# A change to a kernel

A Trainium2 kernel in raw Bass. Each change is traced through the code before it is run; then its result is given, and at the end why.

## The inputs

The reference program's inputs, by name, type and shape:

~~~text
x: float32 [4, 256, 256]
ctx_2048: float32 [4, 256, 256]
mask_Bx1xS2_ff0: float32 [4, 1, 256]
mask_BxSxS2_ff0: float32 [4, 256, 256]
L0_attn_Wq: float32 [256, 3072]
L0_attn_Wkv_a: float32 [256, 128]
L0_attn_kv_norm_w: float32 [64]
L0_attn_Wkv_b: float32 [64, 4096]
L0_attn_Wo: float32 [2048, 256]
L0_ffn_W: float32 [256, 256]
L0_ffn_gate_w: float32 [8, 256]
L0_ffn_A: float32 [8, 16, 256]
L0_ffn_B: float32 [8, 256, 16]
L1_attn_Wq: float32 [256, 2048]
L1_attn_Wk: float32 [256, 128]
L1_attn_Wv: float32 [256, 128]
L1_attn_Wo: float32 [2048, 256]
L1_xattn_Wq: float32 [256, 256]
L1_xattn_bq: float32 [256]
L1_xattn_Wkv: float32 [256, 512]
L1_xattn_bkv: float32 [512]
L1_xattn_Wp: float32 [256, 256]
L1_xattn_bp: float32 [256]
L1_ffn_lut: float32 [16]
L1_ffn_gate_idx: int32 [688, 256]
L1_ffn_up_idx: int32 [688, 256]
L1_ffn_down_idx: int32 [256, 688]
L2_attn_pre_norm_w: float32 [256]
L2_attn_w_a: float32 [256, 256]
L2_attn_w_i: float32 [256, 256]
L2_attn_w_v: float32 [256, 256]
L2_attn_out_proj_w: float32 [256, 256]
L2_attn_decay_bias: float32 [256]
L2_attn_ffn_norm_w: float32 [256]
L2_attn_w_gate_up: float32 [256, 2048]
L2_attn_w_down: float32 [1024, 256]
L2_xattn_w: float32 [256]
L2_xattn_u: float32 [256]
L2_ffn_gate_w: float32 [1024, 256]
L2_ffn_gate_b: float32 [1024]
L2_ffn_val_w: float32 [1024, 256]
L2_ffn_val_b: float32 [1024]
L2_ffn_out_w: float32 [256, 1024]
L2_ffn_out_b: float32 [256]
L3_attn_w_qkv: float32 [256, 768]
L3_attn_b_qkv: float32 [768]
L3_attn_w_out: float32 [256, 256]
L3_attn_b_out: float32 [256]
L3_xattn_wq: float32 [256, 256]
L3_xattn_bq: float32 [256]
L3_xattn_wk: float32 [256, 256]
L3_xattn_bk: float32 [256]
L3_xattn_wv: float32 [256, 256]
L3_xattn_bv: float32 [256]
L3_xattn_wo: float32 [256, 256]
L3_xattn_bo: float32 [256]
L3_ffn_W1: float32 [7, 256, 256]
L3_ffn_Wg: float32 [7, 256, 256]
L3_ffn_W2: float32 [7, 256, 256]
L3_ffn_Ws1: float32 [256, 256]
L3_ffn_Wsg: float32 [256, 256]
L3_ffn_Ws2: float32 [256, 256]
L3_ffn_gate_w: float32 [256, 7]
L3_ffn_gate_b: float32 [7]
L3_ffn_biases: float32 [7]
~~~

## The kernel

This version passes the check below. Parts that the changes do not touch are left out, as marked.

~~~python
import math
import numpy as np
import concourse.bass as bass
from concourse import mybir
from concourse.alu_op_type import AluOpType as ALU
ACT = mybir.ActivationFunctionType
AX = mybir.AxisListType
F32 = mybir.dt.float32
BF16 = mybir.dt.bfloat16
F16 = mybir.dt.float16
I16 = mybir.dt.int16
U8 = mybir.dt.uint8
I32 = mybir.dt.int32
U32 = mybir.dt.uint32
P = 128
NB, S, D = 4, 256, 256
TB = S // P
NT = NB * TB
CB = TB * D
KH = D // P
# ... lines 21 to 25 left out
HR = ROPE // 2
# ... lines 27 to 34 left out
CHUNK = 64
# ... lines 36 to 44 left out
    def up(self, *key):
        self.n += self.step
        if key:
            self.at[key] = self.n
        return self.sem, self.step
    def all(self, *key):
        self.at[key] = self.n
    def now(self):
        return self.sem, self.n
# ... lines 54 to 65 left out
        if asked and all(x is MEET for x in asked.values()):
# ... lines 67 to 77 left out
def products(t, out, pairs, start=True, stop=True):
    n = len(pairs)
    for i, (lhs_t, rhs) in enumerate(pairs):
        ins = t.matmul(out, lhs_t, rhs, start=start and i == 0, stop=stop and i == n - 1)
    return ins
def turns(t, ident, moves):
    for out, src in moves:
        ins = t.transpose(out, src, ident[0:src.shape[0], 0:src.shape[0]])
# ... lines 86 to 89 left out
    def take(self, cols, dt=F32):
        words = cols if dt in (F32, I32, U32) else -(-cols // 2)
        r = self.region[:, self.at:self.at + words]
        self.at += words
        assert self.at <= self.region.shape[1], (self.at, self.region.shape)
        return r if dt == F32 else r.bitcast(dt)
# ... lines 96 to 99 left out
def build(nc, d, out):
# ... lines 101 to 105 left out
    pair = [nc.alloc_psum_tensor(f"banks{i}{i + 1}", [P, 1024], F32) for i in (0, 2, 4)]
    rest_ = [nc.alloc_psum_tensor(f"bank{i}", [P, 512], F32) for i in range(6, 8)]
    banks = [Bank(x[:, c * 512:(c + 1) * 512]) for x in pair for c in range(2)] + [Bank(x) for x in rest_]
# ... lines 109 to 116 left out
    id_f = sb("identity", P)
# ... lines 118 to 121 left out
    xt = sb("normed_t", KH * NB * S)
    tiny = sb("tiny", 256)
# ... lines 124 to 126 left out
    big_b = sb("big_b", 4096)
# ... lines 128 to 132 left out
    def x_of(b):
        return x[:, b * CB:(b + 1) * CB]
# ... lines 135 to 137 left out
    W = {}
# ... lines 139 to 192 left out
        up = loaded[n].up if n in loaded else None
# ... lines 194 to 259 left out
    ts, vs, as_, gs = signal("tensor_steps"), signal("vector_steps"), signal("scalar_steps"), signal("gpsimd_steps")
    normed_v, normed_a = signal("normed_by_vector"), signal("normed_by_scalar")
    turned, xt_v, xt_a = signal("normed_turned"), signal("normed_t_by_vector"), signal("normed_t_by_scalar")
# ... lines 263 to 282 left out
            g.tensor_tensor(nm[:, c], nm[:, c], rs[:, c], ALU.mult).then_inc(*gs.up(s, "scale", b))
    def copied_t(b, src, half=False):
        return (xt.rearrange("p (k c) -> p k c", k=KH)[:, :, b * S:(b + 1) * S],
                src[:, 0:KH * S].rearrange("p (k c) -> p k c", k=KH))
# ... lines 287 to 292 left out
    def norm_vector(s, nf, bank_of=None, batches=range(NB)):
# ... lines 294 to 300 left out
    def norm_scalar(s, nf, bank_of=None, batches=range(NB), both=False):
        for b in batches:
            a.wait_ge(*(yield gs, s, "scale", b))
            for i in range(2 * b + (not both), 2 * b + 2):
                ins = a.activation(nf[:, i * D:(i + 1) * D], x[:, i * D:(i + 1) * D], ACT.Identity,
                                   scale=rs[:, i:i + 1], bias=nm[:, i:i + 1])
# ... lines 307 to 309 left out
    def token_turns(ps, src, ident):
        return turns(t, ident, [(ps[:, k * S + i * P:k * S + (i + 1) * P], src[:, i * D + k * P:i * D + (k + 1) * P])
                                for i in range(TB) for k in range(KH)])
    def norm_tensor(s, nf, bank_of, batches=range(NB), by_scalar=False):
# ... lines 314 to 337 left out
        for _ in range(n):
# ... lines 339 to 371 left out
        for _ in range(n):
# ... lines 373 to 389 left out
    class Attention:
        def __init__(self, s, dt, dv, scale, causal, outs=None, q_cols=0, depth=2, turned_in=None):
            w, st = Cut(work), Cut(small)
# ... lines 393 to 412 left out
        _, b, p, m = unit(n)
# ... lines 414 to 423 left out
        _, b, p, m = unit(n)
# ... lines 425 to 473 left out
    def exponentials_scalar(A, n, src_of=score_bank):
        k = n % 2
        for hh in range(2):
# ... lines 477 to 482 left out
            for i in range(TB):
                c = slice(A.ko[i], A.ko[i] + A.kw[i])
                ins = a.activation(e[:, c], src[:, c], ACT.Exp, bias=A.mx[k][:, 2 * hh + i:2 * hh + i + 1], scale=A.scale,
                                   accum_out=A.ls[k][:, 2 * hh + i:2 * hh + i + 1])
# ... lines 487 to 543 left out
    def l0_attention():
# ... lines 545 to 552 left out
        ssq, krs = tiny[:, 32:40], tiny[:, 40:48]
        nf = big_a[:, 0:NB * CB]
# ... lines 555 to 566 left out
        def tensor():
# ... lines 568 to 603 left out
            for n in range(UNITS + 8):
                if 0 <= n - 6 < UNITS:
                    yield from heads_tensor(A, n - 6, head_moves(n - 6))
                if n < UNITS and n % 2 == 0:
                    gg, b, _, m = unit(n)
                    for i in range(TB):
                        bank, empty = A.next_bank(("q", m, i), (vs, s, "rope2", m, i))
# ... lines 611 to 614 left out
                if 0 <= n - 2 < UNITS:
                    u = n - 2
                    _, b, p, m = unit(u)
                    bank, empty = A.next_bank(("qt", u), (q_t_v if u % 2 else q_t_a, s, u))
# ... lines 619 to 643 left out
        def vector():
# ... lines 645 to 647 left out
            for b in range(NB):
# ... lines 649 to 651 left out
                x1, x2 = kv[b][:, :, 64:96], kv[b][:, :, 96:128]
# ... lines 653 to 664 left out
            for n in range(UNITS + 8):
# ... lines 666 to 670 left out
                if n < UNITS and n % 2 == 0:
                    _, b, _, m = unit(n)
                    q = qb[b % 2].rearrange("p (t h c) -> p t h c", t=TB, h=HG)
                    for i in range(TB):
                        v.wait_ge(*(yield q_lora, s, m, i))
                        bank = A.bank01["q", m, i]
                        x1 = bank.f[:, 256:384].rearrange("p (h c) -> p h c", c=HR)
# ... lines 678 to 702 left out
        def scalar():
            yield from norm_scalar(s, nf, low)
            for b in range(NB):
                a.wait_ge(*(yield ts, s, "kv", b))
                for i in range(TB):
                    ins = a.activation(work[:, (b * 2 + i) * 64:(b * 2 + i + 1) * 64], kv[b][:, i, 0:LORA], ACT.Square,
                                       accum_out=ssq[:, 2 * b + i:2 * b + i + 1])
# ... lines 710 to 829 left out
    def l0_cross():
        s = "l0x"
        nf = big_a[:, 0:NB * CB]
# ... lines 833 to 835 left out
        largest, scale, f, by_f = tiny[:, 32:33], tiny[:, 33:34], tiny[:, 34:35], tiny[:, 35:36]
# ... lines 837 to 974 left out
        nf = big_a[:, 0:NB * CB]
# ... lines 976 to 1064 left out
    def l1_attention():
# ... lines 1066 to 1068 left out
        nf, c2 = big_a[:, 0:NB * CB], Cut(big_a, NB * CB)
# ... lines 1070 to 1079 left out
        def tensor():
# ... lines 1081 to 1095 left out
            for n in range(UNITS + 6):
                if 0 <= n - 4 < UNITS:
                    yield from heads_tensor(A, n - 4, head_moves(n - 4))
                if n < UNITS and n % 2 == 0:
                    gg, b, _, m = unit(n)
                    for hp in range(HG // 2):
                        bank, empty = A.next_bank(("q", m, hp), (q_lora, s, m, hp))
# ... lines 1103 to 1126 left out
                if n in (33, 35, 37):
                    b = (n - 33) // 2
                    bank, empty = A.next_bank(("xt", b), (xt_a, "l1x", b))
# ... lines 1130 to 1204 left out
    def l1_cross():
# ... lines 1206 to 1215 left out
        nf = l1x_nf
# ... lines 1217 to 1258 left out
        def tensor():
# ... lines 1260 to 1272 left out
            for n in range(N + 14):
# ... lines 1274 to 1298 left out
                if (i := ended_at(n - 12)) is not None:
# ... lines 1300 to 1302 left out
                    products(t, out_bank(i)[:, 0:D], [(ot[i % 2][:, j * P:(j + 1) * P], wp[j]) for j in range(KH)]).then_inc(*out_made.up(s, i))
# ... lines 1304 to 1306 left out
        def vector():
# ... lines 1308 to 1350 left out
            for n in range(N + 14):
# ... lines 1352 to 1365 left out
                if (i := ended_at(n - 13)) is not None:
                    v.wait_ge(*(yield gs, s, "bias", i))
# ... lines 1368 to 1377 left out
        def scalar():
            for i in range(NT):
                a.activation(key_slots(i)[:, :, :, 3, :], id_f.rearrange("p (r e c) -> p r e c", r=H // 2, e=2)[:, :, :, 0:1].broadcast_to([P, H // 2, 2, HD]),
                             ACT.Identity, scale=0.0).then_inc(*as_.up())
# ... lines 1382 to 1384 left out
            for b in range(NB):
                for n in range(3):
# ... lines 1387 to 1390 left out
                    for i in range(TB):
                        a.copy(key_slots(b * TB + i)[:, :, :, n, :], pairs(kr[b % 2] if n else kv[b % 2], i)).then_inc(*as_.up())
                    as_.all(s, "part", b, n)
                as_.all(s, "split", b)
                if b == 1:
                    a.wait_ge(*(yield vs, s, "value_scale"))
                    for k in range(KH):
                        a.activation(v16[k], vtf[:, k * 1024:(k + 1) * 1024], ACT.Identity, scale=rv[:, k:k + 1]).then_inc(*as_.up(s, "rounded", k))
# ... lines 1399 to 1403 left out
            for k in range(KH):
                a.activation(wp[k], wp[k], ACT.Identity, scale=sv[:, k:k + 1]).then_inc(*as_.up(s, "weights"))
            yield MEET
            for n in range(N + 11):
# ... lines 1408 to 1412 left out
                if n < N:
# ... lines 1414 to 1416 left out
                    a.activation(eb[n % 6].bitcast(U8), wide[n % 3], ACT.Exp, bias=mx[:, n:n + 1], scale=sq[:, n:n + 1],
                                 accum_out=ls[:, n:n + 1]).then_inc(*exped.up(s, n))
                if (i := ended_at(n - 10)) is not None:
# ... lines 1420 to 1422 left out
                    a.copy(ot[i % 2], out_bank(i)[:, D:2 * D]).then_inc(*o_t_a.up(s, i))
            yield MEET
        def gpsimd():
            yield from norm_gpsimd(s, [3])
            for b in range(NB):
                for n in range(2):
                    g.wait_ge(*(yield as_, s, "part", b, n))
                    if n == 0 and b >= 2:
                        g.wait_ge(*(yield as_, s, "split", b - 2))
                    for i in range(TB):
                        g.tensor_tensor(pairs(kr[b % 2], i), pairs(kr[b % 2] if n else kv[b % 2], i), key_slots(b * TB + i)[:, :, :, n, :], ALU.subtract).then_inc(*gs.up())
# ... lines 1434 to 1441 left out
            for n in range(N):
# ... lines 1443 to 1447 left out
                if n % H == 4:
                    x_i = x[:, n // H * D:(n // H + 1) * D]
                    g.tensor_tensor(x_i, x_i, W["bp4"], ALU.add).then_inc(*gs.up(s, "bias", n // H))
# ... lines 1451 to 1481 left out
    class Gated:
        def __init__(self, s, per, groups, gates, ups, pieces, hid, down, batch, turned, emptied):
            self.s, self.per, self.groups, self.n = s, per, groups, per * groups
            self.gates, self.ups, self.pieces, self.hid, self.down = gates, ups, pieces, hid, down
            self.batch, self.turned, self.emptied = batch, turned, emptied
# ... lines 1487 to 1489 left out
    def of_batch(b, k):
        return xt[:, k * NB * S + b * S:k * NB * S + (b + 1) * S]
    def gated_tensor(F, between):
        for q in range(F.n + 1):
            if q < F.n:
                g = q // F.per
                b = F.batch(g)
                if q % F.per == 0:
                    t.wait_ge(*(yield F.turned(b)))
                if q >= 3:
                    t.wait_ge(*(yield gated_, F.s, q - 3))
                for c, w_ in enumerate(F.gates(q)):
                    ins = products(t, banks[q % 3 * 2].f[0:w_(0).shape[1], c * S:(c + 1) * S], [(w_(k), of_batch(b, k)) for k in range(KH)])
                ins.then_inc(*hid_gate.up(F.s, q))
                for c, w_ in enumerate(F.ups(q)):
                    ins = products(t, banks[q % 3 * 2 + 1].f[0:w_(0).shape[1], c * S:(c + 1) * S], [(w_(k), of_batch(b, k)) for k in range(KH)])
                ins.then_inc(*hid_up.up(F.s, q))
            if q and q % F.per == 0:
# ... lines 1508 to 1511 left out
                for i in range(TB):
                    ins = products(t, banks[6 + g % 2].f[:, i * D:(i + 1) * D],
                                   [(hid[r, j * S + i * P:j * S + (i + 1) * P], w_) for j, (r, w_) in enumerate(F.down(g))])
# ... lines 1515 to 1544 left out
    gam = tiny[:, 100:106]
    def ternary_vector():
        tmp = work[:, 2048:4096]
        v.wait_ge(*(yield ternary_in, "all"))
        for n, src in enumerate((W["wg8"][:, 0:2048], W["wg8"][:, 2048:4096], W["wo8"])):
            gm, dst = gam[:, 2 * n:2 * n + 2], W["tn8"][n]
            v.tensor_reduce(gm[:, 0:1], src, AX.X, ALU.add, apply_absolute_value=True).then_inc(*vs.up(TERNARY, "sums", n))
# ... lines 1552 to 1560 left out
            v.tensor_scalar(tmp, tmp, MAGIC, 1.0, ALU.subtract, ALU.min).then_inc(*vs.up())
# ... lines 1562 to 1565 left out
    def ternary_gpsimd(n):
        g.wait_ge(*(yield vs, TERNARY, "sums", n))
        g.partition_all_reduce(gam[:, 2 * n:2 * n + 1], gam[:, 2 * n:2 * n + 1], P, bass.bass_isa.ReduceOp.add).then_inc(*gs.up(TERNARY, "mean", n))
    REC = "l2a"
    rec_nf, rec_hn = big_a[:, 0:NB * CB], big_a[:, NB * CB:]
    rec_var, rec_r = tiny[:, 32:40], tiny[:, 40:48]
    def rec_gpsimd(b):
        c = slice(b * TB, (b + 1) * TB)
        yield from norm_gpsimd(REC, [b])
        g.tensor_tensor(rec_var[:, c], rs[:, c], rs[:, c], ALU.mult).then_inc(*gs.up())
        g.wait_ge(*gs.now())
        g.tensor_tensor(rec_var[:, c], rec_var[:, c], mv.rearrange("p (t k) -> p k t", k=2)[:, 1, c], ALU.mult).then_inc(*gs.up())
        g.wait_ge(*gs.now())
        rsqrt_gpsimd(rec_r[:, c], rec_var[:, c], 1.0, 1e-6).then_inc(*gs.up(REC, "r", b))
    def rec_scaled_vector(part, b, r, weight):
        for i in range(b * TB, (b + 1) * TB):
            c_ = slice(i * D, (i + 1) * D)
            ins = v.scalar_tensor_tensor(rec_hn[:, c_], rec_nf[:, c_], r[:, i:i + 1], weight, ALU.mult, ALU.mult)
        ins.then_inc(*vs.up(REC, part, b))
    def rec_vector(b):
        v.wait_ge(*(yield gs, REC, "r", b))
        v.wait_ge(*(yield normed_v, REC, b))
# ... lines 1588 to 1601 stand in the diff
        s = "l1f"
        wgu = lut_w[:, 0:2 * KH * INTER].rearrange("p (k c) -> p k c", k=KH)
        wd = lut_w[:, 2 * KH * INTER:]
        nf = big_a[:, 0:NB * CB]
        TAIL = 64
        FULL = INTER - TAIL
        blocks = [slice(j * P, min(FULL, (j + 1) * P)) for j in range(NJ1 - 1)]
        last = blocks[-1].stop - blocks[-1].start
        upper = slice(P - TAIL, P)
        def weight(at, r):
            return lambda k: wgu[:, k, at + r.start:at + r.stop]
        def gates(q):
            own = [weight(0, r) for r in blocks] + [weight(0, slice(FULL, FULL + 2 * TAIL))]
            return own[q % 3 * 2:q % 3 * 2 + 2]
        def ups(q):
            return [weight(INTER + TAIL, r) for r in blocks[q % 3 * 2:q % 3 * 2 + 2]]
        def pieces(q):
            return BOTH if q % 3 < 2 else [(slice(0, S), slice(0, last), slice(0, last)), (slice(S, 2 * S), slice(0, TAIL), upper)]
        def down(g):
            return [(slice(0, r.stop - r.start), wd[0:r.stop - r.start, j * D:(j + 1) * D]) for j, r in enumerate(blocks)] + \
                   [(upper, wd[upper, (NJ1 - 1) * D:])]
        F = Gated(s, NJ1 // 2, NB, gates, ups, pieces, [big_b[:, i * NJ1 * S:(i + 1) * NJ1 * S] for i in range(2)], down, lambda g: g,
                  lambda b: (xt_a, s, b), lambda g: (xt_a, REC, "rec", g - 2) if g >= 2 else (xt_a, s, g + 2))
        def tensor():
            def later(q):
                if q == 0:
                    yield from norm_tensor(s, nf, high, [3], by_scalar=True)
                if q in (6, 9, 12):
                    yield from rec_turn_tensor("rec", q // 3 - 2)
            yield from gated_tensor(F, later)
            yield MEET
        def vector():
# ... lines 1634 to 1637 left out
            def ternary(q):
                if q in (5, 8, 11):
                    yield from norm_vector(REC, rec_nf, None, [q // 3 - 1])
# ... lines 1641 to 1646 left out
        def scalar():
            def later(q):
                if q in (5, 8, 11):
                    yield from norm_scalar(REC, rec_nf, None, [q // 3 - 1])
                if q in (7, 10, 13):
                    yield from rec_turn_scalar("rec", q // 3 - 2)
            yield from norm_scalar(s, nf, None, [3], both=True)
            yield from turned_scalar(s, 3, high)
            yield from gated_scalar(F, later)
            yield MEET
        def gpsimd():
            yield from norm_gpsimd(s, [3])
            for n in range(3):
                yield from ternary_gpsimd(n)
                yield from rec_gpsimd(n)
            yield MEET
        def sync():
            load_ternary()
            load(6)
            yield MEET
        return tensor, vector, scalar, gpsimd, sync
    def l2_attention():
        s = "l2a"
# ... lines 1670 to 1680 stand in the diff
        F = Gated(s, NI, NB, lambda q: weights(0, q), lambda q: weights(FFN2, q), lambda q: BOTH,
# ... lines 1682 to 1712 stand in the diff
                for i in range(TB):
# ... lines 1714 to 1727 stand in the diff
                if q in (8, 16):
                    yield from turned_vector("l2x", q // 4 - 2, high)
            v.wait_ge(*(yield loaded[6], "all"))
# ... lines 1731 to 1788 stand in the diff
            def later(q):
                if q in (6, 10, 14):
                    yield from norm_scalar("l2x", nf, None, [q // 4 - 1])
                if q == 12:
# ... lines 1793 to 1840 stand in the diff
            yield from rec_gpsimd(3)
            g.memset(mask01, 1.0).then_inc(*gs.up())
# ... lines 1843 to 1858 stand in the diff
            load(7)
            yield MEET
        return tensor, vector, scalar, gpsimd, sync
    def l2_cross():
        s = "l2x"
        BIG = -1.0e38
        nf = big_a[:, 0:NB * CB]
        c = Cut(arena_a)
        buf = [[*(c.take(KH * (S + 1)) for _ in range(3)), *(c.take(512) for _ in range(6))] for _ in range(2)]
        c = Cut(big_b)
        rest = [[work[:, 512 * (b + 1):512 * (b + 2)], c.take(512), c.take(512)] for b in range(NB)]
        wseg = work[:, 0:512]
        def seg(r):
            return r.rearrange("p (k t) -> p k t", k=KH)
        def prev(r):
            return seg(r)[:, :, 0:S]
        def nxt(r):
            return seg(r)[:, :, 1:S + 1]
        def keys(b):
            return seg(xt)[:, :, b * S:(b + 1) * S]
        def values(b):
            return seg(ctx_t)[:, :, b * S:(b + 1) * S]
        def tensor():
            yield from norm_tensor(s, nf, high, [3])
            for b in range(NB):
                t.wait_ge(*(yield vs, s, "y", b))
                turns(t, id_f, [(banks[2 + b].f[:, i * D + k * P:i * D + (k + 1) * P], rest[b][1][:, k * S + i * P:k * S + (i + 1) * P])
                                for i in range(TB) for k in range(KH)]).then_inc(*ts.up(s, "y", b))
            yield MEET
        def vector():
# ... lines 1889 to 1892 left out
            vs.all(s, "decay")
            v.wait_ge(*(yield gs, s, "starts"))
            for n in range(NB + 2):
                if n == 1:
                    yield from norm_vector(s, nf, None, [3])
                if 0 <= n - 1 < NB:
                    b = n - 1
                    on, pn, qn, no, ea, e1, a2, e2, ev = buf[b % 2]
# ... lines 1901 to 1918 left out
                if n < NB:
                    b = n
                    on, pn, qn, no, ea, e1, a2, e2, ev = buf[b % 2]
# ... lines 1922 to 1925 left out
                        v.tensor_tensor_scan(nxt(on)[:, k], seg(wseg)[:, k], kt[:, k], BIG, ALU.add, ALU.max).then_inc(*vs.up(s, "on", b, k))
# ... lines 1927 to 1929 left out
                    v.tensor_tensor(seg(e2), kt, nxt(on), ALU.subtract).then_inc(*vs.up(s, "e2", b))
                    v.wait_ge(*vs.now())
                    v.tensor_tensor(seg(ea), prev(on), seg(no), ALU.subtract).then_inc(*vs.up(s, "ea", b))
                if 0 <= n - 1 < NB:
                    b = n - 1
                    d2, d3, d4 = rest[b]
                    v.wait_ge(*(yield as_, s, "inverse", b))
# ... lines 1937 to 1944 left out
        def scalar():
            yield from norm_scalar(s, nf, None, [3])
            for n in range(NB + 1):
                if n == 2:
                    yield from turned_scalar(s, 3, high)
                if n:
# ... lines 1951 to 1954 left out
                    a.activation(d2, d4, ACT.Ln).then_inc(*as_.up())
                    a.wait_ge(*as_.now())
                    a.activation(d2, d2, ACT.Exp, scale=-1.0).then_inc(*as_.up(s, "inverse", b))
                if n < NB:
                    b = n
                    on, pn, qn, no, ea, e1, a2, e2, ev = buf[b % 2]
                    a.wait_ge(*(yield vs, s, "e2", b))
                    a.activation(e2, e2, ACT.Exp).then_inc(*as_.up(s, "e2", b))
                    a.wait_ge(*(yield gs, s, "a2", b))
                    a.activation(a2, a2, ACT.Exp).then_inc(*as_.up(s, "a2", b))
                    a.wait_ge(*(yield vs, s, "ea", b))
                    a.activation(ea, ea, ACT.Exp).then_inc(*as_.up(s, "ea", b))
                    a.wait_ge(*(yield gs, s, "e1", b))
                    for k in range(KH):
                        a.activation(seg(e1)[:, k], seg(e1)[:, k], ACT.Exp, bias=W["wu7"][:, KH + k:KH + k + 1]).then_inc(*as_.up(s, "e1", b, k))
# ... lines 1970 to 1972 left out
        def gpsimd():
            g.memset(wseg, 0.0).then_inc(*gs.up(s, "zero"))
            g.wait_ge(*(yield vs, s, "decay"))
            g.memset(seg(wseg)[:, :, 0:1], BIG).then_inc(*gs.up())
            for i in range(2):
                for r, val in zip(buf[i], (BIG, 0.0, 0.0)):
# ... lines 1979 to 1981 left out
            for n in range(NB + 1):
# ... lines 1983 to 1992 left out
                if n < NB:
# ... lines 1994 to 1999 left out
                    g.tensor_tensor(seg(a2), seg(a2), nxt(on), ALU.subtract).then_inc(*gs.up(s, "a2", b))
                    g.wait_ge(*(yield vs, s, "no", b, KH - 1))
                    g.tensor_tensor(seg(e1), keys(b), seg(no), ALU.subtract).then_inc(*gs.up(s, "e1", b))
# ... lines 2003 to 2013 left out
    def integers_vector(s, dst, src, dq, iv, scale, tmps, tiles=range(NT)):
        lo, hi = tiles[0], tiles[-1] + 1
        v.tensor_reduce(dq[:, lo:hi], src[:, lo * D:hi * D].rearrange("p (t c) -> p t c", c=D), AX.X, ALU.max, apply_absolute_value=True).then_inc(*vs.up())
        v.wait_ge(*vs.now())
        v.tensor_scalar(dq[:, lo:hi], dq[:, lo:hi], *scale).then_inc(*vs.up())
        v.wait_ge(*vs.now())
        v.reciprocal(iv[:, lo:hi], dq[:, lo:hi]).then_inc(*vs.up())
        v.wait_ge(*vs.now())
        for i in tiles:
            c_ = slice(i * D, (i + 1) * D)
            if i - lo >= 2:
                v.wait_ge(*vs.now())
            quantise(dst[:, c_], src[:, c_], iv[:, i:i + 1], tmps[i % 2]).then_inc(*vs.up(s, "integers", i))
    def integers_tensor(s, dst):
        for b in range(NB):
            t.wait_ge(*(yield vs, s, "integers", b * TB + TB - 1))
            if b >= 2:
                t.wait_ge(*(yield xt_a, s, b - 2))
            token_turns(banks[b % 2].h, dst[:, b * CB:(b + 1) * CB], id_b).then_inc(*turned.up(s, b))
    def integers_scalar(s, dst_t):
        for b in range(NB):
            a.wait_ge(*(yield turned, s, b))
            a.copy(dst_t.rearrange("p (k c) -> p k c", k=KH)[:, :, b * S:(b + 1) * S],
                   banks[b % 2].h[:, 0:KH * S].rearrange("p (k c) -> p k c", k=KH)).then_inc(*xt_a.up(s, b))
# ... lines 2038 to 2042 left out
    def l2_ffn():
        s = "l2f"
        nf = big_a[:, 0:NB * CB]
# ... lines 2046 to 2055 left out
        dq, iv, fg, fv = (tiny[:, 40 + 8 * i:48 + 8 * i] for i in range(4))
        do_, io = tiny[:, 72:80], tiny[:, 80:88]
        def tensor():
            yield from integers_tensor(s, xq)
            for n in range(NT + 4):
                if n < NT:
                    for z in range(2):
                        t.wait_ge(*(yield xt_a, s, max(n // TB, 3 if n == 0 else 0)))
                        t.wait_ge(*(yield vs, s, "weights", z))
                        for c_ in range(2):
                            if n:
                                t.wait_ge(*(yield hid_up, s, n - 1, z, c_))
                            products(t, banks[2 * z + c_].f, [(lhs(xqt, n, k), (vq if z else gq)[:, k * 1024 + c_ * 512:k * 1024 + (c_ + 1) * 512])
                                                              for k in range(KH)]).then_inc(*hid_gate.up(s, n, z, c_))
                if 0 <= n - 3 < NT:
                    i = n - 3
                    for c_ in range(2):
                        t.wait_ge(*(yield gs, s, "hidden", i))
                        if i:
                            t.wait_ge(*(yield h_t_a, s, i - 1, c_))
                        turns(t, id_b, [(banks[4 + c_].h[:, j * P:(j + 1) * P], hq[i % 3][:, (4 * c_ + j) * P:(4 * c_ + j + 1) * P])
                                        for j in range(4)]).then_inc(*h_in_psum.up(s, i, c_))
                if 0 <= n - 4 < NT:
# ... lines 2079 to 2081 left out
                    if i % TB == 0 and b >= 2:
                        t.wait_ge(*(yield xt_a, "l3a", b - 2))
                    for c_ in range(2):
                        t.wait_ge(*(yield h_t_a, s, i, c_))
# ... lines 2086 to 2092 left out
        def vector():
# ... lines 2094 to 2100 left out
            for n in range(NT + 4):
                if n < NT:
                    v.wait_ge(*vs.now())
                    for z, (o, f) in enumerate(((ga[n % 3], fg), (va[n % 2], fv))):
                        for c_ in range(2):
                            v.wait_ge(*(yield hid_gate, s, n, z, c_))
# ... lines 2107 to 2110 left out
                            v.scalar_tensor_tensor(o[:, c_ * 512:(c_ + 1) * 512], banks[2 * z + c_].f, f[:, n:n + 1],
                                                   W["b8"][:, z * 1024 + c_ * 512:z * 1024 + (c_ + 1) * 512], ALU.mult, ALU.add).then_inc(*hid_up.up(s, n, z, c_))
                if 0 <= n - 1 < NT:
# ... lines 2114 to 2119 left out
                    v.reciprocal(io[:, i:i + 1], do_[:, i:i + 1]).then_inc(*vs.up(s, "inverse", i))
                    v.wait_ge(*vs.now())
                    v.tensor_scalar(do_[:, i:i + 1], do_[:, i:i + 1], gam[:, 4:5], None, ALU.mult).then_inc(*vs.up())
                if 0 <= n - 4 < NT and (n - 4) % TB == TB - 1:
# ... lines 2124 to 2128 left out
                    for i in range(b * TB, (b + 1) * TB):
                        xs = x[:, i * D:(i + 1) * D]
                        v.scalar_tensor_tensor(xs, y.f[:, i % TB * D:(i % TB + 1) * D], do_[:, i:i + 1], xs, ALU.mult, ALU.add).then_inc(*added.up(s, b, i % TB))
# ... lines 2132 to 2194 left out
    Q_SLOTS = ((0, 3), (3, 6), (6, 8))
# ... lines 2196 to 2222 left out
    def parts_scalar(N, m, n):
# ... lines 2224 to 2226 left out
        lo, hi = Q_SLOTS[n]
# ... lines 2228 to 2238 left out
    def narrow_turns_tensor(N, u):
        A = N.A
        _, b, p, m = unit(u)
        bank, empty = A.next_bank(("qt", u), (q_t_v if u % 2 else q_t_a, A.s, u))
# ... lines 2243 to 2326 left out
    CROSS = "l3x"
# ... lines 2328 to 2355 left out
    def cross_weights_tensor(A, n):
        bank, empty = A.next_bank(("w", n), (as_, CROSS, "weights", n))
# ... lines 2358 to 2362 left out
    def cross_weights_scalar(A, n):
        a.wait_ge(*(yield ts, CROSS, "weights", n))
        bank = A.bank01["w", n]
        a.activation(cross_swb[n], bank.f[:, 0:D], ACT.Copy, scale=1.0 if n else HD ** -0.5).then_inc(*as_.up())
        a.copy(cross_wqt[n], bank.h[:, 512:1024]).then_inc(*as_.up(CROSS, "weights", n))
    def l3_attention():
        s = "l3a"
        nf = big_a[:, 0:NB * CB]
# ... lines 2371 to 2385 left out
        def qkv_tensor(m):
            b, gg = batch_and_group(m)
            bank, empty = A.next_bank(("q", m), (vs, s, "values", m))
# ... lines 2389 to 2396 left out
        def qkv_vector(m):
# ... lines 2398 to 2405 left out
            bias = W["bqkv9"][:, gg * 192:(gg + 1) * 192].rearrange("p (o c) -> p o c", o=1).broadcast_to([P, TB, 192])
# ... lines 2407 to 2453 left out
        def masked_maxima(u):
            for hh in range(2):
                m, bank = A.mx[u % 2][:, 2 * hh:2 * hh + 2], score_bank(u, hh)
# ... lines 2457 to 2567 left out
    def l3_cross():
        s, so = "l3x", "l3x_out"
        nf = big_a[:, 0:NB * CB]
# ... lines 2571 to 2578 left out
        dq, iv = cross_dq, cross_iv
# ... lines 2580 to 2586 left out
        def bias(gg, lo, hi):
            return W["b10"][:, gg * 192 + lo:gg * 192 + hi].rearrange("p (o c) -> p o c", o=1).broadcast_to([P, TB, hi - lo])
        def project_tensor(m):
            gg, b = m // 4, m % 4
            bank, empty = A.next_bank(("q", m), (vs, s, "keys", m))
# ... lines 2592 to 2599 left out
        def project_vector(m):
            gg, b = m // 4, m % 4
            v.wait_ge(*(yield q_made, s, m))
            s3, p3 = of_tiles(s_[b]), of_tiles(A.bank01["q", m].f[:, 0:384])
# ... lines 2604 to 2637 left out
        def vector():
# ... lines 2639 to 2645 left out
            for b in range(NB):
# ... lines 2647 to 2649 left out
                for i in range(TB):
                    c_ = slice(i * D, (i + 1) * D)
# ... lines 2652 to 2668 left out
        def gpsimd():
            yield from norm_gpsimd(s, [3])
            yield MEET
            for n in range(UNITS):
                m = n // 2
                if n % 2 == 0:
                    s3 = of_tiles(s_[m % 4])
# ... lines 2676 to 2694 left out
        nf = big_a[:, 0:NB * CB]
# ... lines 2696 to 2852 left out
    down, up = i["L1_ffn_down_idx"].T, i["L1_ffn_up_idx"].T
# ... lines 2854 to 2895 left out
~~~

## The check

Each version is built for the chip and then run in the instruction-level simulator with its race detector on. The run must end, and the outputs must be finite and agree with the reference within bounds. A version can fail by a data race, a semaphore race, a deadlock, NaN or inf, wrong values, a read of memory that it has not written, or a refusal by the build. The simulator fills memory that was never written with NaN and refuses most reads of bytes that still belong to an earlier tile.

## Change 1, to the kernel above

~~~diff
--- before.py
+++ after.py
@@ -1588,14 +1588,16 @@
         v.wait_ge(*(yield normed_a, REC, b))
         v.wait_ge(*(yield loaded[6], "all"))
         rec_scaled_vector("rec", b, rec_r, W["pn6"])
+    def rec_bank(part, b):
+        return banks[4 + b] if part == "ffn" else banks[6 + b % 2]
     def rec_turn_scalar(part, b):
         a.wait_ge(*(yield turned, REC, part, b))
-        a.copy(*copied_t(b, banks[6 + b % 2].f)).then_inc(*xt_a.up(REC, part, b))
+        a.copy(*copied_t(b, rec_bank(part, b).f)).then_inc(*xt_a.up(REC, part, b))
     def rec_turn_tensor(part, b, empty=None):
         t.wait_ge(*(yield vs, REC, part, b))
         if empty:
             t.wait_ge(*(yield empty))
-        token_turns(banks[6 + b % 2].f, rec_hn[:, b * CB:(b + 1) * CB], id_f).then_inc(*turned.up(REC, part, b))
+        token_turns(rec_bank(part, b).f, rec_hn[:, b * CB:(b + 1) * CB], id_f).then_inc(*turned.up(REC, part, b))
     ALL = slice(0, P)
     BOTH = [(slice(0, 2 * S), ALL, ALL)]
     def l1_ffn():
@@ -1670,11 +1672,13 @@
         nf = rec_nf
         states = big_b[:, 0:NB * KH * S]
         c = Cut(arena_b)
-        buf = [[c.take(1024), c.take(512), c.take(512), big_b[:, 2048 + 512 * i:2560 + 512 * i]] for i in range(NB)]
+        buf = [[c.take(512), c.take(512), c.take(512), c.take(512), big_b[:, 2048 + 512 * i:2560 + 512 * i]] for i in range(NB)]
         mask01, junk = work[:, 2048:2560], work[:, 2560:2560 + D]
         ndb = tiny[:, 250:252]
         ssq, r2 = tiny[:, 56:64], tiny[:, 64:72]
         CLIP = -math.log(1e-10)
+        PAIRS = [(0, 1), (2, 3)]
+        a_bank, i_bank, v_bank = [0, 1, 4, 5], [2, 3, 0, 1], [2, 3, 4, 5]
         NI = FFN2 // (2 * P)
         def weights(at, q):
             return [lambda k, j=2 * (q % NI) + c: W["wgu6"][:, k * 2 * FFN2 + at + j * P:k * 2 * FFN2 + at + (j + 1) * P] for c in range(2)]
@@ -1682,31 +1686,37 @@
                   [arena_b[:, i * NI * 512:(i + 1) * NI * 512] for i in range(2)],
                   lambda g: [(ALL, W["wd6"][:, j * D:(j + 1) * D]) for j in range(FFN2 // P)], lambda g: g,
                   lambda b: (xt_a, s, "ffn", b), lambda g: xt_of("l2x", g - 2) if g >= 2 else (xt_a, s, "ffn", g + 2))
+        def projected(j, b, bank):
+            for k2 in range(KH):
+                ins = products(t, bank.f[:, k2 * S:(k2 + 1) * S],
+                               [(W["wa6"][:, j * 512 + k * D + k2 * P:j * 512 + k * D + (k2 + 1) * P], of_batch(b, k)) for k in range(KH)])
+            ins.then_inc(*ts.up(s, "aiv", b, j))
         def tensor():
             def later(q):
-                if q == 0:
-                    for b in (2, 3):
-                        yield from rec_turn_tensor("ffn", b, (xt_a, s, "ffn", b - 2))
+                if q < 2:
+                    yield from rec_turn_tensor("ffn", 2 + q)
+                if q == 1:
+                    t.wait_ge(*(yield xt_a, s, "ffn", 1))
                 if q in (7, 11, 15):
                     yield from norm_tensor("l2x", nf, high, [q // 4 - 1])
             t.wait_ge(*(yield loaded[6], "all"))
+            for pair in PAIRS:
+                for b in pair:
+                    t.wait_ge(*(yield xt_a, s, "rec", b))
+                    projected(0, b, banks[a_bank[b]])
+                if pair == PAIRS[0]:
+                    yield from rec_turn_tensor("rec", 3, (xt_a, s, "rec", 1))
+                for b in pair:
+                    if b >= 2:
+                        t.wait_ge(*(yield as_, s, "z", 0, b - 2))
+                    projected(1, b, banks[i_bank[b]])
             for b in range(NB):
-                if b == 1:
-                    yield from rec_turn_tensor("rec", 3, (xt_a, s, "rec", 1))
-                t.wait_ge(*(yield xt_a, s, "rec", b))
-                for j, bank in enumerate((banks[b % 2], banks[2 + b % 2], banks[4 + b])):
-                    if b >= 2 and j < 2:
-                        t.wait_ge(*(yield as_, s, "z", b - 2, j))
-                    if b >= 2 and j == 2:
-                        t.wait_ge(*(yield xt_a, s, "rec", b))
-                    for k2 in range(KH):
-                        ins = products(t, bank.f[:, k2 * S:(k2 + 1) * S],
-                                       [(W["wa6"][:, j * 512 + k * D + k2 * P:j * 512 + k * D + (k2 + 1) * P],
-                                         xt[:, k * NB * S + b * S:k * NB * S + (b + 1) * S]) for k in range(KH)])
-                    ins.then_inc(*ts.up(s, "aiv", b, j))
+                t.wait_ge(*(yield as_, s, "z", 1 - b // 2, b))
+                projected(2, b, banks[v_bank[b]])
             for b in range(NB):
+                if b >= 2:
+                    yield from rec_turn_tensor("ffn", b - 2)
                 t.wait_ge(*(yield vs, s, "states", b))
-                t.wait_ge(*(yield vs, s, "iv", 2 + b % 2))
                 if b >= 2:
                     t.wait_ge(*(yield vs, s, "x1", b - 2))
                 st = states[:, b * 512:(b + 1) * 512]
@@ -1714,14 +1724,53 @@
                     ins = products(t, banks[6 + b % 2].f[:, i * D:(i + 1) * D],
                                    [(st[:, k * S + i * P:k * S + (i + 1) * P], W["wop6"][:, k * D:(k + 1) * D]) for k in range(KH)])
                 ins.then_inc(*ts.up(s, "out", b))
-            for b in range(2):
-                yield from rec_turn_tensor("ffn", b, (vs, s, "x1", b + 2))
+            yield from rec_turn_tensor("ffn", 1)
             yield from gated_tensor(F, later)
             yield MEET
         def vector():
             def evacuate(b):
+                v.wait_ge(*(yield gs, s, "x", b))
                 finish(s, b, banks[6 + b % 2].f)
-                yield from ()
+            def roots(b):
+                z, _, u_, _, _ = buf[b]
+                v.wait_ge(*(yield gs, s, "clip", b))
+                v.scalar_tensor_tensor(u_, z, 2.0, z, ALU.add, ALU.mult).then_inc(*vs.up(s, "u", b))
+            def exponents(b):
+                _, i_, u_, t_, cl = buf[b]
+                v.wait_ge(*(yield as_, s, "ln", b))
+                v.tensor_tensor_scan(cl, mask01, t_, 0.0, ALU.mult, ALU.add).then_inc(*vs.up(s, "sums", b))
+                v.wait_ge(*(yield as_, s, "ln_u", b))
+                v.scalar_tensor_tensor(u_, u_, 0.5, t_, ALU.mult, ALU.subtract).then_inc(*vs.up())
+                v.wait_ge(*(yield as_, s, "ln_i", b))
+                v.wait_ge(*vs.now())
+                v.scalar_tensor_tensor(t_, cl, CLIP, i_, ALU.min, ALU.subtract).then_inc(*vs.up())
+                v.wait_ge(*vs.now())
+                v.scalar_tensor_tensor(u_, u_, 0.5 * math.log(1e-8), t_, ALU.max, ALU.add).then_inc(*vs.up(s, "exponent", b))
+            def states_of(b):
+                cd, ci, u_, _, _ = buf[b]
+                st = states[:, b * 512:(b + 1) * 512]
+                v.wait_ge(*(yield as_, s, "factor", b))
+                v.wait_ge(*(yield ts, s, "aiv", b, 2))
+                v.tensor_tensor(ci, u_, banks[v_bank[b]].f, ALU.mult).then_inc(*vs.up())
+                v.wait_ge(*vs.now())
+                v.tensor_tensor_scan(u_, mask01, ci, 0.0, ALU.mult, ALU.add).then_inc(*vs.up())
+                s3, c3, u3 = (r.rearrange("p (k t) -> p k t", k=KH) for r in (st, cd, u_))
+                v.wait_ge(*vs.now())
+                v.tensor_tensor(s3[:, :, 0:CHUNK], u3[:, :, 0:CHUNK], c3[:, :, 0:CHUNK], ALU.mult).then_inc(*vs.up())
+                for lo in range(CHUNK, S, CHUNK):
+                    v.wait_ge(*vs.now())
+                    for k in range(KH):
+                        c_ = slice(k * S + lo, k * S + lo + CHUNK)
+                        v.scalar_tensor_tensor(st[:, c_], u_[:, c_], st[:, k * S + lo - 1:k * S + lo], cd[:, c_], ALU.add, ALU.mult).then_inc(*vs.up())
+                vs.all(s, "states", b)
+            def added_to_normed(b):
+                xs = nf[:, b * CB:(b + 1) * CB]
+                v.wait_ge(*(yield ts, s, "out", b))
+                v.tensor_tensor(xs, banks[6 + b % 2].f, xs, ALU.add).then_inc(*vs.up(s, "x1", b))
+            def scaled(b):
+                v.wait_ge(*(yield gs, s, "r2", b))
+                v.wait_ge(*vs.now())
+                rec_scaled_vector("ffn", b, r2, W["fn6"])
             def later(q):
                 if q in (6, 10, 14):
                     yield from norm_vector("l2x", nf, None, [q // 4 - 1])
@@ -1731,58 +1780,24 @@
             v.tensor_scalar(ndb, W["db6"], -1.0, None, ALU.mult).then_inc(*vs.up(s, "bias"))
             yield from norm_vector(s, nf, None, [3])
             yield from rec_vector(3)
-            for b in range(NB):
-                z, u_, t_, cl = buf[b]
-                v.wait_ge(*(yield as_, s, "ln", b))
-                v.tensor_scalar(t_, z[:, 0:512], CLIP, None, ALU.min).then_inc(*vs.up(s, "clip", b))
-                v.wait_ge(*vs.now())
-                if b == 0:
-                    v.wait_ge(*(yield gs, s, "mask"))
-                v.tensor_tensor_scan(cl, mask01, t_, 0.0, ALU.mult, ALU.add).then_inc(*vs.up(s, "sums", b))
-            for b in range(NB):
-                z, u_, t_, cl = buf[b]
-                v.wait_ge(*(yield as_, s, "sig", b))
-                v.wait_ge(*(yield ts, s, "aiv", b, 2))
-                v.tensor_tensor(z[:, 512:], z[:, 512:], banks[4 + b].f, ALU.mult).then_inc(*vs.up(s, "iv", b))
-                v.wait_ge(*(yield as_, s, "decay", b))
-                v.tensor_scalar(cl, cl, CLIP, None, ALU.min).then_inc(*vs.up(s, "cl", b))
-                v.wait_ge(*(yield as_, s, "inverse", b))
-                v.tensor_tensor(cl, cl, z[:, 512:], ALU.mult).then_inc(*vs.up())
-            for b in range(NB):
-                u_ = buf[b][1]
-                v.wait_ge(*(yield gs, s, "u", b))
-                v.tensor_scalar(u_, u_, 1e-8, None, ALU.max).then_inc(*vs.up(s, "u", b))
-            for n in range(NB + 1):
+            v.wait_ge(*(yield gs, s, "mask"))
+            for b in PAIRS[0]:
+                yield from roots(b)
+            for b in PAIRS[0]:
+                yield from exponents(b)
+            for b in PAIRS[1]:
+                yield from roots(b)
+            v.wait_ge(*(yield turned, s, "rec", NB - 1))
+            for n in range(NB + 2):
+                if n == 2:
+                    for b in PAIRS[1]:
+                        yield from exponents(b)
                 if n < NB:
-                    b = n
-                    z, u_, cd, ci = buf[b]
-                    st = states[:, b * 512:(b + 1) * 512]
-                    v.wait_ge(*(yield as_, s, "root", b))
-                    v.wait_ge(*vs.now())
-                    v.tensor_tensor(ci, ci, u_, ALU.mult).then_inc(*vs.up())
-                    v.wait_ge(*vs.now())
-                    v.tensor_tensor_scan(st, mask01, ci, 0.0, ALU.mult, ALU.add).then_inc(*vs.up())
-                    v.wait_ge(*vs.now())
-                    v.tensor_tensor(st, st, cd, ALU.mult).then_inc(*vs.up())
-                    s4, c4, t4 = (r.rearrange("p (k t) -> p k t", k=KH) for r in (st, cd, u_))
-                    for ch in range(1, S // CHUNK):
-                        lo = ch * CHUNK
-                        v.wait_ge(*vs.now())
-                        v.tensor_tensor(t4[:, :, lo:lo + CHUNK], c4[:, :, lo:lo + CHUNK],
-                                        s4[:, :, lo - 1:lo].broadcast_to([P, KH, CHUNK]), ALU.mult).then_inc(*vs.up())
-                        v.wait_ge(*vs.now())
-                        v.tensor_tensor(s4[:, :, lo:lo + CHUNK], s4[:, :, lo:lo + CHUNK], t4[:, :, lo:lo + CHUNK], ALU.add).then_inc(*vs.up())
-                    vs.all(s, "states", b)
-                if n:
-                    b = n - 1
-                    xs = nf[:, b * CB:(b + 1) * CB]
-                    v.wait_ge(*(yield ts, s, "out", b))
-                    v.tensor_tensor(xs, banks[6 + b % 2].f, xs, ALU.add).then_inc(*vs.up(s, "x1", b))
-            v.wait_ge(*(yield turned, s, "rec", NB - 1))
-            for b in range(NB):
-                v.wait_ge(*(yield gs, s, "r2", b))
-                rec_scaled_vector("ffn", b, r2, W["fn6"])
-            v.wait_ge(*(yield gs, s, "x"))
+                    yield from states_of(n)
+                if 0 <= n - 1 < NB:
+                    yield from added_to_normed(n - 1)
+                if 0 <= n - 2 < NB:
+                    yield from scaled(n - 2)
             yield from gated_vector(F, evacuate, later)
             yield MEET
         def scalar():
@@ -1793,48 +1808,47 @@
                     yield from turned_scalar("l2x", 1, high)
             yield from norm_scalar(s, nf, None, [3])
             a.wait_ge(*(yield vs, s, "bias"))
-            for b in range(NB):
-                z = buf[b][0]
-                a.wait_ge(*(yield ts, s, "aiv", b, 0))
-                for k2 in range(KH):
-                    ins = a.activation(z[:, k2 * S:(k2 + 1) * S], banks[b % 2].f[:, k2 * S:(k2 + 1) * S], ACT.Exp, scale=-1.0, bias=ndb[:, k2:k2 + 1])
-                ins.then_inc(*as_.up(s, "z", b, 0))
-                a.wait_ge(*(yield ts, s, "aiv", b, 1))
-                a.activation(z[:, 512:], banks[2 + b % 2].f, ACT.Exp, scale=-1.0).then_inc(*as_.up(s, "z", b, 1))
-                if b == 0:
-                    yield from rec_turn_scalar("rec", 3)
-            for b in range(NB):
-                z = buf[b][0]
-                if b == 0:
+            for n in range(len(PAIRS) + 1):
+                if n < len(PAIRS):
+                    for b in PAIRS[n]:
+                        z = buf[b][0]
+                        a.wait_ge(*(yield ts, s, "aiv", b, 0))
+                        for k2 in range(KH):
+                            c_ = slice(k2 * S, (k2 + 1) * S)
+                            ins = a.activation(z[:, c_], banks[a_bank[b]].f[:, c_], ACT.Exp, scale=-1.0, bias=ndb[:, k2:k2 + 1])
+                        ins.then_inc(*as_.up(s, "z", 0, b))
+                    if n == 0:
+                        yield from rec_turn_scalar("rec", 3)
+                    for b in PAIRS[n]:
+                        a.wait_ge(*(yield ts, s, "aiv", b, 1))
+                        a.activation(buf[b][1], banks[i_bank[b]].f, ACT.Exp, scale=-1.0).then_inc(*as_.up(s, "z", 1, b))
+                if n:
+                    for b in PAIRS[n - 1]:
+                        z, _, u_, _, cl = buf[b]
+                        a.wait_ge(*(yield vs, s, "sums", b))
+                        a.activation(z, cl, ACT.Exp, scale=-1.0).then_inc(*as_.up())
+                        a.wait_ge(*(yield vs, s, "exponent", b))
+                        a.activation(u_, u_, ACT.Exp).then_inc(*as_.up(s, "factor", b))
+                if n < len(PAIRS):
                     a.wait_ge(*as_.now())
-                a.activation(z, z, ACT.Ln, bias=1.0).then_inc(*as_.up(s, "ln", b))
-            for b in range(NB):
-                z, u_, t_, cl = buf[b]
-                if b == 0:
-                    a.wait_ge(*as_.now())
-                a.wait_ge(*(yield vs, s, "clip", b))
-                a.activation(z, z, ACT.Exp, scale=-1.0).then_inc(*as_.up(s, "sig", b))
-                a.wait_ge(*(yield vs, s, "sums", b))
-                a.activation(t_, cl, ACT.Exp, scale=-1.0).then_inc(*as_.up(s, "decay", b))
-                a.wait_ge(*(yield vs, s, "cl", b))
-                a.activation(cl, cl, ACT.Exp).then_inc(*as_.up(s, "inverse", b))
-            for b in range(NB):
-                u_ = buf[b][1]
-                a.wait_ge(*(yield vs, s, "u", b))
-                a.activation(u_, u_, ACT.Ln).then_inc(*as_.up())
-            a.wait_ge(*as_.now())
-            for b in range(NB):
-                u_ = buf[b][1]
-                a.activation(u_, u_, ACT.Exp, scale=0.5).then_inc(*as_.up(s, "root", b))
-            for b in range(NB):
-                a.wait_ge(*(yield vs, s, "x1", b))
-                for i in range(b * TB, (b + 1) * TB):
-                    if i:
-                        a.wait_ge(*as_.now())
-                    a.activation(junk, nf[:, i * D:(i + 1) * D], ACT.Square, accum_out=ssq[:, i:i + 1]).then_inc(*as_.up())
-                as_.all(s, "squares", b)
-            for b in range(NB):
-                yield from rec_turn_scalar("ffn", b)
+                    for b in PAIRS[n]:
+                        z, _, u_, t_, _ = buf[b]
+                        a.wait_ge(*(yield vs, s, "u", b))
+                        a.activation(t_, z, ACT.Ln, bias=1.0).then_inc(*as_.up(s, "ln", b))
+                        a.activation(u_, u_, ACT.Ln).then_inc(*as_.up(s, "ln_u", b))
+                    for b in PAIRS[n]:
+                        i_ = buf[b][1]
+                        a.activation(i_, i_, ACT.Ln, bias=1.0).then_inc(*as_.up(s, "ln_i", b))
+            for b in range(NB + 2):
+                if b < NB:
+                    a.wait_ge(*(yield vs, s, "x1", b))
+                    for i in range(b * TB, (b + 1) * TB):
+                        if i:
+                            a.wait_ge(*as_.now())
+                        a.activation(junk, nf[:, i * D:(i + 1) * D], ACT.Square, accum_out=ssq[:, i:i + 1]).then_inc(*as_.up())
+                    as_.all(s, "squares", b)
+                if 0 <= b - 2:
+                    yield from rec_turn_scalar("ffn", b - 2)
             yield from gated_scalar(F, later)
             yield MEET
         def gpsimd():
@@ -1843,16 +1857,17 @@
             g.wait_ge(*gs.now())
             g.memset(mask01.rearrange("p (c i) -> p c i", i=CHUNK)[:, :, 0:1], 0.0).then_inc(*gs.up(s, "mask"))
             for b in range(NB):
-                z, u_, _, _ = buf[b]
-                g.wait_ge(*(yield as_, s, "sig", b))
-                g.tensor_tensor(u_, z[:, 0:512], z[:, 0:512], ALU.mult).then_inc(*gs.up())
-                g.wait_ge(*gs.now())
-                g.tensor_scalar(u_, u_, -1.0, 1.0, ALU.mult, ALU.add).then_inc(*gs.up(s, "u", b))
+                z = buf[b][0]
+                g.wait_ge(*(yield as_, s, "z", 0, b))
+                g.tensor_scalar(z, z, 1e10, 1e-30, ALU.min, ALU.max).then_inc(*gs.up(s, "clip", b))
             for b in range(NB):
                 c = slice(b * TB, (b + 1) * TB)
                 g.wait_ge(*(yield as_, s, "squares", b))
                 rsqrt_gpsimd(r2[:, c], ssq[:, c], 1.0 / D, 1e-6).then_inc(*gs.up(s, "r2", b))
-            g.tensor_tensor(x, x, nf, ALU.add).then_inc(*gs.up(s, "x"))
+            g.wait_ge(*(yield vs, s, "ffn", NB - 1))
+            for b in range(NB):
+                x_b, nf_b = x_of(b), nf[:, b * CB:(b + 1) * CB]
+                g.tensor_tensor(x_b, x_b, nf_b, ALU.add).then_inc(*gs.up(s, "x", b))
             yield from norm_gpsimd("l2x", range(3))
             yield MEET
         def sync():
~~~

### Trace

**Step 1. The hunks in order.**
- `rec_bank`: "ffn" turns go to banks 4..7, "rec" turns stay in 6/7.
- `buf`: five 512-word parts instead of a 1024-word part and three others.
- New `PAIRS`, `a_bank`, `i_bank`, `v_bank`.
- Tensor: projections run by gate (0, 1, 2) and by pair. "ffn" turns move into the output loop, after it, and into `later`.
- Vector: `roots`, `exponents`, `states_of`, `added_to_normed` and `scaled` replace the old loops, and `evacuate` waits per batch.
- Scalar: exps and logs by pair, then squares interleaved with the ffn copies.
- GpSimd: clips `z`, and adds `nf` to `x` per batch after `vs "ffn" 3`.

**Step 2. Space.** The old arena_b take was 4*(1024+512+512) = 8192 words. The new one is 4*(4*512) = 8192. `cl` stays at `big_b[2048+512i]`, and `states` is `big_b[0:2048]`. No growth and no overlap.

**Step 3. Projection banks.**
- Pair 0: gate 0 goes to banks 0 and 1, rec turn 3 to bank 7 after `xt_a rec 1`, gate 1 to banks 2 and 3.
- Pair 1: gate 0 goes to banks 4 and 5. Gate 1 goes to banks 0 and 1 after `as_ z 0 0` and `z 0 1`, which are the exps that read those banks.
- Gate 2: b=0 waits `z 1 0` (bank 2), b=1 `z 1 1` (bank 3), b=2 `z 0 2` (bank 4), b=3 `z 0 3` (bank 5). Each matches its bank's reader.

Could banks 0..5 still be read from l1_ffn? Its last down product consumes the hidden pieces taken from them, and PE matmuls run in program order. The wait before that product is left out. Rec 3 in bank 7 follows `vs rec 3`, which descends from the final l1f addition.

**Step 4. Output loop banks.** Bank 6 for out 0 last held rec 2, whose copy `xt_a rec 2` is waited. Bank 7 for out 1 held rec 3, also waited. Out 2 and out 3 wait `x1 0` and `x1 1`. At b=2, turn ffn 0 enters bank 4, which is `v_bank[2]`. It waits `vs ffn 0`, issued by `scaled(0)` at vector n=2, after `states_of(2)` read bank 4 and waited on `vs.now()`. At b=3, ffn 1 enters bank 5 after `scaled(1)` at n=3, following `states_of(3)`. Both are ordered.

**Step 5. A doubled turn.** For b=3 the loop runs `rec_turn_tensor("ffn", b - 2)`, which is ffn 1. After the loop `rec_turn_tensor("ffn", 1)` runs again. Does the second write of bank 5 race with scalar's copy? `up` stores `self.at[key] = self.n`, so the second call replaces the key's value. Which value scalar gets depends on when its generator is answered. Scalar asks for `turned ffn 1` at its b=3, only after `x1 3` has been emitted, and `x1 3` needs `out 3`. After emitting out 3, tensor's next request is `vs ffn 1`, already emitted. A driver that answers tensor first, as in the returned tuple, emits the second turn before answering scalar. Scalar then waits for the second count, and the copy follows both identical writes. The driver lines are left out. If it gave the first count, the second write could meet the copy in bank 5, a bank conflict. The two turns are ordered on PE and write the same data, since `rec_hn` batch 1 is not altered between them.

**Step 6. Gated stage banks.** q=0 uses banks 0 and 1 after `xt_a ffn 0`. Bank 0's last reader, `z 1 2`, precedes `factor 2`, then `states 2`. q=1 uses banks 2 and 3, whose readers `states_of(0)` and `states_of(1)` are waited. q=2 uses 4 and 5: ffn 0's copy is waited at q=0, and ffn 1's by the `q == 1` line of `later`. ffn 2 in bank 6 waits `vs ffn 2`, after `x1 2`; ffn 3 in bank 7 likewise. The down products wait `xt_a ffn g+2` for g=0,1. All close.

**Step 7. Waiting order.**
- Scalar n=0 needs `u 0` and `u 1`: vector roots need `clip`, which needs only `z 0 b`.
- Vector exponents 0,1 need ln, ln_u, ln_i from scalar n=0.
- Scalar n=1 does z for 2,3, then needs `exponent 0,1`, then `u 2,3`. Vector roots(2,3) precede its main loop.
- Vector n=2 needs the logs of 2,3. Scalar n=2 needs exponents 2,3, emitted before `states_of(2)`.
- Tensor b=2 needs `scaled(0)`, which needs `r2 0`, squares 0 and `x1 0`. Out 2 follows, then `x1 2` at n=3, `scaled(1)`, turn 1, out 3.
- Scalar b=2 asks `x1 2`, which does not need the ffn 0 copy. No cycle is visible.
- GpSimd's `vs ffn 3` comes after all `r2`, and vector reaches it before gated_vector.

**Step 8. Buffer hazards.** `z`: exp, then GpSimd clip (after `z 0 b`), vector read after `clip`, Ln after `u`, then exp of `-cl` after `sums`. `u_`: vector, scalar Ln, vector after `ln_u`, scalar exp after `exponent`. `t_`: overwritten after `wait_ge(*vs.now())`, which covers the scan and the u_ op reading it. `i_`: Ln follows `as_.now()`. In `states_of`, each chunk waits before reading the pointer column `lo-1`; the two k ops are independent. The vector page warns that a same-engine scalar operand is stale without a semaphore, and that wait is present. `cd` is written before `factor` on scalar, in one count. `rec_hn` is overwritten after `turned rec 3`. `scaled` has `vs.now()` between x1 and its read.

**Step 9. Arithmetic.** With z=e^-a, 1-sig² = z(z+2)/(1+z)². So the log of the root is 0.5·ln(u)-ln(1+z), as coded, with floor 0.5·ln(1e-8). Adding min(cl,CLIP)-ln(1+e^-i) gives inverse times input gate. Clipping z to 1e10 gives ln about 23.026 = CLIP; the lower clip keeps u positive at 2e-30. The chunk recurrence st = (u + last)·cd equals the old sum. Scan resets come from mask01, waited once.

**Step 10. Legality and x.** Each vector op has at most one PSUM tensor input, and GpSimd touches only SBUF. `evacuate` waits `gs x b`, emitted under that key. The adds read `nf` after `vs ffn 3`, so after every x1; l2x norms rewrite it later, after the x chain.

**Step 11. Weighing.** The riskiest access is the second turn of ffn 1 into bank 5. It is closed by `self.at[key] = self.n` together with scalar reaching its request only after out 3, and it leans on the hidden driver. Most of the rest closes on printed waits; the one before l1_ffn's down product is left out. The forecast is a pass, with a PSUM data race as the alternative.

Verdict before the run: it passes the check (chance of passing: 77 in 100).

### Result

The version was refused by the build.

~~~text
AssertionError: Valid range for Ln on the Scalar Engine is [-1.8446744073709552e19, 1.8446744073709552e19], got 1e20
~~~

## Trying a fix

The message gives Ln's limit, about 1.845e19 or 2^64, and an input of 1e20. GpSimd clips `z` to 1e10. `roots` then forms (z+2)*z, about 1e20, in `u_`, and `a.activation(u_, u_, ACT.Ln)` receives it. The added squared-size product sets off the fault; `ln(1+z)` sees only about 1e10. A repair must shrink the argument without changing the result. Lowering the clip to about 4e9 would replace CLIP by 22.1 in the decay sums and so change them. Dividing `u_` by 16 on VectorE gives 6.25e18. Half the logarithm is then lower by ln 4, so the floor must drop equally, and the exponential is a quarter, which `states_of` can restore with a factor of 4.

~~~diff
--- before.py
+++ after.py
@@ -1735,5 +1735,7 @@
                 z, _, u_, _, _ = buf[b]
                 v.wait_ge(*(yield gs, s, "clip", b))
-                v.scalar_tensor_tensor(u_, z, 2.0, z, ALU.add, ALU.mult).then_inc(*vs.up(s, "u", b))
+                v.scalar_tensor_tensor(u_, z, 2.0, z, ALU.add, ALU.mult).then_inc(*vs.up())
+                v.wait_ge(*vs.now())
+                v.tensor_scalar(u_, u_, 0.0625, None, ALU.mult).then_inc(*vs.up(s, "u", b))
             def exponents(b):
                 _, i_, u_, t_, cl = buf[b]
@@ -1746,5 +1748,5 @@
                 v.scalar_tensor_tensor(t_, cl, CLIP, i_, ALU.min, ALU.subtract).then_inc(*vs.up())
                 v.wait_ge(*vs.now())
-                v.scalar_tensor_tensor(u_, u_, 0.5 * math.log(1e-8), t_, ALU.max, ALU.add).then_inc(*vs.up(s, "exponent", b))
+                v.scalar_tensor_tensor(u_, u_, 0.5 * math.log(1e-8 / 16), t_, ALU.max, ALU.add).then_inc(*vs.up(s, "exponent", b))
             def states_of(b):
                 cd, ci, u_, _, _ = buf[b]
@@ -1752,5 +1754,5 @@
                 v.wait_ge(*(yield as_, s, "factor", b))
                 v.wait_ge(*(yield ts, s, "aiv", b, 2))
-                v.tensor_tensor(ci, u_, banks[v_bank[b]].f, ALU.mult).then_inc(*vs.up())
+                v.scalar_tensor_tensor(ci, u_, 4.0, banks[v_bank[b]].f, ALU.mult, ALU.mult).then_inc(*vs.up())
                 v.wait_ge(*vs.now())
                 v.tensor_tensor_scan(u_, mask01, ci, 0.0, ALU.mult, ALU.add).then_inc(*vs.up())
~~~

The largest Ln input becomes 6.25e18 and the smallest about 1.25e-31, both positive and in range. The powers of two cancel exactly apart from the logarithm's rounding, so decay and floor keep their meaning. The extra vector step waits for its producer, and key "u" moves to the last write, so ScalarE reads the scaled value. No space is added. The remaining risk is a fault behind this one, above all the doubled turn of batch 1 into bank 5. Chance of passing: 77 in 100.

The patched version passed the check.

The run confirms that the check now accepts the logarithm and that the outputs agree within bounds; the patched version was not run on a chip. The patch cures the fault for the check and keeps the clip at 1e10. It costs one more VectorE instruction and a wait in `roots`. The three edits were run together, so none is proven alone. The doubled turn remains, and this run brought out no fault from it.

## Why change 1 failed

The deciding rule comes from the printed message: an input of Ln on the Scalar Engine must lie within the printed range, and being positive and finite is not enough. Clips on the factors do not by themselves keep their product in that range. Before the change, this logarithm took 1 minus a square, floored at 1e-8, so its input lay between 1e-8 and 1 however large `z` grew.

On a chip. The message does not say what a chip would do with an input of 1e20 to Ln. The build refuses this version, so no program exists and nothing reaches a chip.

The trace in hindsight. Step 9 went wrong. It took the clip's upper bound only as far as `ACT.Ln, bias=1.0` on `z`, giving 23.026, and used the lower bound to show `u` positive at 2e-30. It never put 1e10 into (z + 2)·z. The printed `1e10` and `z, 2.0, z, ALU.add, ALU.mult` give 1e20 in one multiplication, a size that called for a range check on the table function.

Step 10 was too narrow: it tested operand placement and not the range of an activation's input. Step 11 was wrong to forecast a pass and to name a PSUM data race as the only alternative: waits that close do not bound the value that reaches `ACT.Ln`. Step 5's double turn of ffn 1 is not this failure; the patched version has it too.

To carry over. When a change replaces a bounded quantity fed to `ACT.Ln` by a product of clipped values, put both clip limits through the product and compare each result with the Scalar Engine's Ln range of about ±1.8e19.
